# A change to a kernel

A Trainium2 kernel in Tile. Each change is traced through the code before it is run; then its result is given, and at the end why.

## The inputs

From the reference program:

~~~python
kernel_name = 'mk_conv_preact_d2_conv_nhwc128_61e03d'
~~~

The reference program's inputs, by name, type and shape:

~~~text
x: float32 [32, 56, 56, 128]
L0_conv_rpb_table: float32 [169, 4]
L0_conv_w_qkv: float32 [384, 128]
L0_conv_w_proj: float32 [128, 128]
L0_conv_b_proj: float32 [128]
L1_conv_w0: float32 [128, 128, 32]
L1_conv_w1: float32 [128, 128, 32]
L1_conv_W1: float32 [128, 512]
L1_conv_b1: float32 [512]
L1_conv_W2: float32 [512, 128]
L1_conv_b2: float32 [128]
~~~

## The kernel

This version passes the check below.

~~~python
from contextlib import ExitStack
import numpy as np
import concourse.bass as bass
import concourse.tile as tile
from concourse import mybir
from concourse._compat import with_exitstack
F32 = mybir.dt.float32
AF = mybir.ActivationFunctionType
ALU = mybir.AluOpType
AX = mybir.AxisListType
P = 128
S = 56
C = 128
WS = 7
SS = 3
NH = 4
HD = C // NH
WT = WS * WS
NWR = S // WS
RT = WS * S
NT = S * S
NM = 32
FF = 512
NF = FF // P
TC = 2 * S
NCH = NT // TC
NG = NT // (8 * S)
GT = 8 * S
NL = 4 * S
JP = 64
HB = 512
HALVES = (slice(0, P // 2), slice(P // 2, P))
SQRT_S = float(np.sqrt(float(S)))
QS = HD ** (-0.5)
FF_GROUPS = (HB, HB, HB, HB, HB, 320, 256)
FF_AT = (8, 9, 10, 12, 13, 14, 15)
KB = 32
CONV_BEGIN = NWR + 3
@with_exitstack
def swin_fourier_kernel(
    ctx: ExitStack,
    tc: tile.TileContext,
    x: bass.AP,
    rpb_rev: bass.AP,
    w_qkv_t: bass.AP,
    w_proj_t: bass.AP,
    b_proj: bass.AP,
    w0: bass.AP,
    w1: bass.AP,
    W1: bass.AP,
    b1: bass.AP,
    W2: bass.AP,
    b2: bass.AP,
    shift_mask: bass.AP,
    group_avg: bass.AP,
    dct: bass.AP,
    idct_w: bass.AP,
    idct_h: bass.AP,
    out: bass.AP,
):
    nc = tc.nc
    NB = x.shape[0]
    const = ctx.enter_context(tc.tile_pool(name="const", bufs=1))
    big = ctx.enter_context(tc.tile_pool(name="big", bufs=1))
    work = ctx.enter_context(tc.tile_pool(name="work", bufs=2))
    small = ctx.enter_context(tc.tile_pool(name="small", bufs=2))
    psum = ctx.enter_context(tc.tile_pool(name="psum", bufs=2, space=bass.MemoryType.PSUM))
    dram = ctx.enter_context(tc.tile_pool(name="dram", bufs=2, space=bass.MemoryType.DRAM))
    def bank(tag, bufs):
        return psum.tile([P, HB], F32, tag=tag, name=tag, bufs=bufs)
    def attn_bank():
        return bank("pa", 4)
    def conv_bank():
        return bank("pc", 4)
    def chunks_of(t, b, n0, n1):
        tok = t[b].rearrange("h w c -> (h w) c")
        wrap = (S - SS) // 2
        if n0 < wrap:
            e = min(n1, wrap)
            part = tok[SS * S + n0 * TC : SS * S + e * TC].rearrange("(n p) c -> p n c", p=TC)
            yield n0, e, slice(0, TC), part
        if n0 <= wrap < n1:
            yield wrap, wrap + 1, slice(0, S), t[b, S - 1].unsqueeze(1)
            yield wrap, wrap + 1, slice(S, TC), t[b, 0].unsqueeze(1)
        if n1 > wrap + 1:
            a = max(n0, wrap + 1)
            t0 = (2 * a + SS) % S * S
            part = tok[t0 : t0 + (n1 - a) * TC].rearrange("(n p) c -> p n c", p=TC)
            yield a, n1, slice(0, TC), part
    def halved(dst, lhsT, rhs, start=True, stop=True):
        for p in range(0, dst.shape[0], P // 2):
            ps = slice(p, min(p + P // 2, dst.shape[0]))
            nc.tensor.matmul(dst[ps], lhsT=lhsT[:, ps], rhs=rhs, start=start, stop=stop)
    def load_tokens(im, i):
        n0, n1 = WS * i // 2, WS * (i + 1) // 2
        t = work.tile([TC, 4, C], F32, tag="xr", name="xr", bufs=2)
        for a, e, p, src in chunks_of(x, im.b, n0, n1):
            nc.sync.dma_start(t[p, a - n0 : e - n0], src)
        im.xr[i] = t
    def add_bias(im, i):
        n = WS * (i + 1) // 2 - WS * i // 2
        piece = im.xr[i][:, :n]
        nc.gpsimd.tensor_tensor(
            piece, piece, bproj.unsqueeze(1).to_broadcast([TC, n, C]), ALU.add
        )
    HW = S // 2
    def load_columns_of(dst, b, k, w0, w1, both=False):
        rows = slice(k * (S - KB), k * (S - KB) + KB)
        for cb in range(C // KB):
            cs = slice(cb * KB, (cb + 1) * KB)
            (nc.scalar if both and cb % 2 else nc.sync).dma_start(dst[cs], x[b, rows, w0:w1, cs])
    def load_quarter(b, k, u):
        t = work.tile([P, HW, KB], F32, tag="xin", name="xin", bufs=1)
        load_columns_of(t, b, k, u * HW, (u + 1) * HW)
        return t
    xins = {}
    for k in range(2):
        first = big.tile([P, NM * S + JP - S], F32, tag="y", name="xin_first", bufs=2)
        first = first[:, : S * KB].rearrange("p (w c) -> p w c", w=S)
        load_columns_of(first, 0, k, 0, S, True)
        for u in range(2):
            xins[0, k, u] = first[:, u * HW : (u + 1) * HW]
    x1 = big.tile([TC, NCH, C], F32, tag="x1", name="x1")
    FIRST = ("gavg", "wqkv", "bproj")
    def const_load(shape, src, name):
        t = const.tile(shape, F32, tag=name, name=name)
        (nc.scalar if name in FIRST else nc.sync).dma_start(t, src)
        return t
    gavg = const_load([P, P], group_avg, "gavg")
    wqkv = const_load([P, 3 * C], w_qkv_t, "wqkv")
    wproj = const_load([P, C], w_proj_t, "wproj")
    bproj = const_load([TC, C], b_proj.partition_broadcast(TC), "bproj")
    rpb = work.tile([P, 4, C], F32, tag="zT", name="rpb").rearrange("p n c -> p (n c)")
    rpb = rpb[:, : NH * WT].rearrange("p (h y x) -> p h y x", h=NH, y=WS)
    nc.vector.memset(rpb, 0.0)
    span = 2 * WS - 1
    with nc.allow_non_contiguous_dma(reason="relative position bias, once"):
        cols = work.tile([P, 4, C], F32, tag="zT", name="rpb_cols").rearrange("p n c -> p (n c)")
        cols = cols[:WS, : NH * span * WS].rearrange("p (h y x) -> p h y x", h=NH, y=span)
        for ix in range(WS):
            src = bass.AP(
                rpb_rev.tensor, rpb_rev.offset + WS - 1 - ix, [[span, NH * span], [1, WS]]
            )
            (nc.scalar if ix % 2 else nc.sync).dma_start(
                cols[ix : ix + 1].rearrange("p h y x -> p (h y) x"), src.unsqueeze(0)
            )
        for iy in range(WS):
            nc.sync.dma_start(
                rpb[iy * WS : (iy + 1) * WS], cols[:, :, WS - 1 - iy : span - iy]
            )
    nc.sync.dma_start(rpb[JP : JP + WT], rpb[0:WT])
    mask_sb = work.tile([P, 4, C], F32, tag="res", name="mask").rearrange("p n c -> p (n c)")
    mask_sb = mask_sb[:, : 4 * WT].rearrange("p (r k j) -> p r k j", r=2, k=2)
    nc.vector.memset(mask_sb, 0.0)
    for hh in range(2):
        rows = slice(hh * JP, hh * JP + WT)
        for k, src in enumerate((shift_mask[:, 0, 0:WT], shift_mask[:, 2, JP : JP + WT])):
            nc.sync.dma_start(mask_sb[rows, :, k], src.rearrange("r p j -> p r j"))
    NP = NWR // 2
    bm = const.tile([P, 2, 2, NP, 2, WT], F32, tag="bm", name="bm")
    nc.gpsimd.memset(bm, 0.0)
    rpb_f = rpb.rearrange("p (t u) y x -> p t u (y x)", u=2)
    def bias_and_mask(engine, r, t, half):
        rows = slice(half * JP, half * JP + WT)
        for k, p0, p1 in ((0, 0, NP - half), (1, NP - half, NP)):
            for p in range(p0, p1):
                engine.tensor_tensor(
                    bm[rows, r, t, p],
                    rpb_f[rows, t],
                    mask_sb[rows, r, k].unsqueeze(1).to_broadcast([WT, 2, WT]),
                    ALU.add,
                )
    for t in range(2):
        for half in range(2):
            bias_and_mask(nc.vector, 0, t, half)
    dct_w = const_load([TC, 2 * NM], dct, "dct_w")
    dct_h = const.tile([TC, 2 * NM], F32, tag="dct_h", name="dct_h")
    for r in range(0, TC, S):
        nc.sync.dma_start(dct_h[r : r + S - SS], dct[r + SS : r + S])
        nc.sync.dma_start(dct_h[r + S - SS : r + S], dct[r : r + SS])
    idctw = const.tile([P, 2 * S], F32, tag="idctw", name="idctw")
    idcth = const.tile([P, S, 2], F32, tag="idcth", name="idcth")
    def back_weights(li):
        if li == 0:
            nc.gpsimd.memset(idctw, 0.0)
            nc.gpsimd.memset(idcth, 0.0)
        with nc.allow_non_contiguous_dma(reason="constant, once"):
            for blk in range(4 * li, 4 * li + 4):
                ls = slice(blk * NM // 2, (blk + 1) * NM // 2)
                modes = slice(blk // 2 * NM + blk % 2, (blk // 2 + 1) * NM, 2)
                nc.sync.dma_start(idctw[ls], idct_w[modes, li * 2 * S : (li + 1) * 2 * S])
                src = idct_h.rearrange("p (h r) -> p h r", r=4)[modes, :, 2 * li : 2 * li + 2]
                nc.sync.dma_start(idcth[ls, : S - SS], src[:, SS:])
                nc.sync.dma_start(idcth[ls, S - SS :], src[:, :SS])
    w1sb = const.tile([P, NM, C], F32, tag="w1sb", name="w1sb")
    w0sb = const.tile([P, NM, C], F32, tag="w0sb", name="w0sb")
    def mix_weights(k):
        dst, src = ((w1sb, w1), (w0sb, w0))[k // 4]
        m = slice(k % 4 * NM // 4, (k % 4 + 1) * NM // 4)
        nc.gpsimd.memset(dst[:, m.start, :1], 0.0)
        nc.sync.dma_start(dst[:, m], src[:, m])
    wff1 = const.tile([P, FF], F32, tag="wff1", name="wff1")
    b1sb = const.tile([P, NF], F32, tag="b1sb", name="b1sb")
    wff2 = const.tile([P, NF, C], F32, tag="wff2", name="wff2")
    b2sb = const.tile([P, C], F32, tag="b2sb", name="b2sb")
    def ff_weights():
        nc.sync.dma_start(wff1, W1)
        nc.sync.dma_start(b1sb, b1.rearrange("(f p) -> p f", p=P))
        nc.sync.dma_start(wff2, W2.rearrange("(f p) o -> p f o", p=P))
        nc.sync.dma_start(b2sb, b2.partition_broadcast(P))
    mhalf = const.tile([P, 1], F32, tag="mhalf", name="mhalf")
    nc.gpsimd.memset(mhalf, -0.5)
    gmean = const.tile([TC, P], F32, tag="gmean", name="gmean")
    nc.gpsimd.memset(gmean, 1.0 / (4 * NT))
    k_sb = big.tile([P, 2, NWR, WT], F32, tag="k", name="k")
    heads = const.tile([P, 2], F32, tag="heads", name="heads")
    nc.vector.memset(heads, 0.0)
    for h in range(NH):
        nc.vector.memset(heads[h * HD : (h + 1) * HD, h % 2 : h % 2 + 1], 1.0)
    q_sb = big.tile([P, RT + JP - WT], F32, tag="q", name="q")
    nc.gpsimd.memset(q_sb, 0.0)
    v_sb = [big.tile([P, NP, C], F32, tag=f"v{i}", name=f"v{i}") for i in range(3)]
    a_sb = [big.tile([P, NH, NP, WT], F32, tag=f"a{i}", name=f"a{i}") for i in range(2)]
    blocks = [
        big.tile([P, 2, NH * NP, KB], F32, tag=f"blocks{i}", name=f"blocks{i}") for i in range(2)
    ]
    for t in blocks:
        nc.gpsimd.memset(t, 0.0)
    class Image:
        pass
    def image_begin(b):
        im = Image()
        im.b = b
        im.half, im.xw, im.xr, im.eT = {}, {}, {}, {}
        return im
    ROWS = (KB, KB + SS)
    def turn_quarter(im, k, u):
        slot = WS * ROWS[k]
        if u == 0:
            im.half[k] = big.tile(
                [P, NWR * WS * ROWS[1] + JP - WT], F32, tag="xw", name="xw", bufs=3
            )
            nc.gpsimd.memset(im.half[k][:, NWR * slot : NWR * slot + JP - WT], 0.0)
        slots = im.half[k][:, : NWR * slot].rearrange("p (j h s) -> p s j h", j=NWR, s=WS)
        slots = slots[:, :, :, :KB]
        xin = xins.pop((im.b, k, u)).rearrange("p (m s) c -> p s m c", s=WS)
        m0, m1 = u * NP, (u + 1) * NP
        nc.vector.transpose(slots[:, : WS - SS, m0:m1], xin[:, SS:])
        if u == 0:
            nc.vector.transpose(slots[:, WS - SS :, NWR - 1], xin[:, :SS, 0])
            nc.vector.transpose(slots[:, WS - SS :, : NP - 1], xin[:, :SS, 1:])
        else:
            nc.vector.transpose(slots[:, WS - SS :, m0 - 1 : m1 - 1], xin[:, :SS])
            if k:
                a, b = (
                    t[:, : NWR * WS * n].rearrange("p (j h s) -> p j h s", j=NWR, s=WS)
                    for t, n in zip((im.half[0], im.half[1]), ROWS)
                )
                nc.vector.tensor_copy(b[:, :, KB:], a[:, :, :SS])
        im.first = (SS * WS, WS * WS)
        windows = im.half[k][:, : NWR * slot].rearrange("p (j t) -> p j t", j=NWR)
        for i in range(NP):
            t0 = im.first[k] + i * WT
            im.xw[NP * k + i] = windows[:, :, t0 : t0 + WT]
    def row_stats(im, i):
        if i == 0:
            im.st = small.tile([P, NWR, 6], F32, tag="st0", name="st0", bufs=2)
        nc.vector.bn_stats(im.st[:, i], im.xw[i])
    stat = const.tile([P, C // 4], F32, tag="stat", name="stat")
    nc.vector.memset(stat, 0.0)
    def image_norm(im):
        GR = C // 16
        def average(out, src):
            sums = small.tile([P, GR], F32, tag="gsums", name="gsums", bufs=2)
            nc.vector.tensor_reduce(
                sums, src.rearrange("p (g c) -> p g c", c=4), axis=AX.X, op=ALU.add
            )
            nc.vector.tensor_scalar(
                out.rearrange("p (g c) -> p g c", c=4),
                sums.unsqueeze(2).to_broadcast([P, GR, 4]),
                0.25,
                None,
                ALU.mult,
            )
        nc.vector.bn_aggr(stat[:, 0:2], im.st)
        turned = small.tile([P, 32], F32, tag="turned", name="turned", bufs=2)
        nc.vector.transpose(turned, stat)
        mean = small.tile([P, 2, 32], F32, tag="gmeans", name="gmeans", bufs=2)
        average(mean[:, 0], turned)
        yield
        nc.vector.tensor_tensor(turned, turned, mean[:, 0], ALU.subtract)
        nc.vector.tensor_tensor(turned, turned, turned, ALU.mult)
        average(mean[:, 1], turned)
        back = small.tile([P, 2, 32], F32, tag="back", name="back", bufs=2)
        nc.vector.transpose(
            back.rearrange("p k c -> p (k c)"), mean.rearrange("p k c -> p (k c)")
        )
        gm = back[:, 0, 0:1]
        im.mean = small.tile([P, 1], F32, tag="mean0", name="mean0")
        nc.vector.tensor_scalar(im.mean, gm, -1.0, None, ALU.mult)
        ve = small.tile([P, 1], F32, tag="ve", name="ve")
        nc.vector.scalar_tensor_tensor(
            out=ve, in0=back[:, 0, 1:2], scalar=1e-5, in1=back[:, 1, 0:1], op0=ALU.add, op1=ALU.add
        )
        rstd = small.tile([P, 1], F32, tag="rstd0", name="rstd0")
        nc.gpsimd.tensor_tensor(rstd, ve, mhalf, ALU.pow)
        im.w = work.tile([P, 3 * C], F32, tag="wn", name="wn")
        im.bias = small.tile([P, 5], F32, tag="bqkv", name="bqkv")
        yield
        nb = small.tile([P, 1], F32, tag="nb0", name="nb0")
        nc.vector.scalar_tensor_tensor(
            out=nb, in0=gm, scalar=-1.0, in1=rstd, op0=ALU.mult, op1=ALU.mult
        )
        nc.scalar.mul(im.w, wqkv, rstd)
        yield
        pb = attn_bank()
        halved(pb[:, 0:1], wqkv[:, 2 * C :], nb)
        nc.vector.tensor_copy(im.bias[:, 2:3], pb[:, 0:1])
        yield
    def attn_qk(im, i):
        def product(part):
            p = attn_bank()
            w = im.w[:, part * C : (part + 1) * C]
            halved(p[:, :RT].rearrange("p (j t) -> p j t", t=WT), w, im.xw[i])
            if i == 0:
                halved(p[:, RT : RT + 1], w, im.mean)
            return p
        pq = product(0)
        if i == 0:
            nc.scalar.mul(im.bias[:, 0:1], pq[:, RT : RT + 1], QS)
        nc.scalar.activation(
            q_sb[:, :RT], pq[:, :RT], AF.Identity, bias=im.bias[:, 0:1], scale=QS
        )
        pk = product(1)
        if i == 0:
            for u in range(2):
                nc.scalar.mul(
                    im.bias[:, 3 + u : 4 + u], pk[:, RT : RT + 1], heads[:, u : u + 1]
                )
        for u in range(2):
            nc.scalar.activation(
                k_sb[:, u],
                pk[:, :RT].rearrange("p (w j) -> p w j", j=WT),
                AF.Identity,
                bias=im.bias[:, 3 + u : 4 + u],
                scale=heads[:, u : u + 1],
            )
    def attn_v(im, i, r):
        pv = attn_bank()
        for w in range(NWR):
            t0 = w * WS * ROWS[i // NP] + im.first[i // NP] + i % NP * WT
            nc.tensor.matmul(
                pv[HALVES[w % 2], w // 2 * C : (w // 2 + 1) * C],
                lhsT=im.half[i // NP][:, t0 : t0 + JP],
                rhs=im.w[:, 2 * C : 3 * C],
                start=True,
                stop=True,
            )
        nc.scalar.copy(v_sb[r % 3].rearrange("j p c -> j (p c)"), pv)
    def attn_scores(im, i, r):
        q, a = q_sb, a_sb[r % 2]
        ps = [attn_bank(), attn_bank()]
        for pr in range(NP):
            for hp in range(2):
                cs = HALVES[hp]
                for e in range(2):
                    w = 2 * pr + e
                    nc.tensor.matmul(
                        ps[hp][HALVES[e], pr * 2 * WT : (pr + 1) * 2 * WT],
                        lhsT=q[cs, w * WT : w * WT + JP],
                        rhs=k_sb[cs, :, w],
                        start=True,
                        stop=True,
                    )
        for hp in range(2):
            nc.vector.tensor_tensor(
                a[:, 2 * hp : 2 * hp + 2, :, 0:WT].rearrange("p u w j -> p w u j"),
                ps[hp][:, :RT].rearrange("p (w u j) -> p w u j", u=2, j=WT),
                bm[:, i // (NWR - 1), hp],
                ALU.add,
            )
    def attn_max(r):
        a3 = a_sb[r % 2].rearrange("p t w j -> p (t w) j")
        mx = small.tile([P, 2 * NWR], F32, tag="mx", name="mx")
        nc.vector.tensor_reduce(mx, a3, axis=AX.X, op=ALU.max)
        nc.gpsimd.tensor_tensor(
            a3, a3, mx.unsqueeze(2).to_broadcast([P, 2 * NWR, WT]), ALU.subtract
        )
    def attn_exp(r):
        a2 = a_sb[r % 2].rearrange("p t w j -> p (t w j)")
        nc.scalar.activation(a2, a2, AF.Exp)
    def attn_recip(r):
        a3 = a_sb[r % 2].rearrange("p t w j -> p (t w) j")
        sm = small.tile([P, 2 * NWR], F32, tag="sm", name="sm")
        nc.vector.tensor_reduce(sm, a3, axis=AX.X, op=ALU.add)
        rs = small.tile([P, 2 * NWR], F32, tag="rs", name="rs")
        nc.vector.reciprocal(rs, sm)
        return rs
    def attn_divide(r, rs):
        a3 = a_sb[r % 2].rearrange("p t w j -> p (t w) j")
        dst = blocks[r % 2]
        lo, hi = (slice(0, KB), slice(KB, JP)), (slice(JP, JP + KB), slice(JP + KB, P))
        halves = [(slice(0, P), slice(0, P), k, k) for k in range(2)]
        for a, b in (lo, hi):
            halves += [(a, b, 1, 0), (b, a, 0, 1)]
        for to, src, k, kb in halves:
            n = (KB, WT - KB)[kb]
            nc.gpsimd.tensor_tensor(
                dst[to, k, :, :n],
                a3[src, :, kb * KB : kb * KB + n],
                rs[src].unsqueeze(2).to_broadcast([src.stop - src.start, 2 * NWR, n]),
                ALU.mult,
            )
    def attn_transpose(im, i, r):
        eT = work.tile([P, NH * NP, JP], F32, tag="eT", name="eT")
        nc.vector.transpose(eT.rearrange("p t (k j) -> p k t j", k=2), blocks[r % 2])
        im.eT[i] = eT
    def attn_values(im, i, r):
        v = v_sb[r % 3]
        po = [attn_bank(), attn_bank()]
        HALF = RT // 2
        po4 = [p[:, :HALF].rearrange("p (r n s) -> p n r s", r=WS, s=WS) for p in po]
        eT = im.eT.pop(i)
        for pr in range(NP):
            for h in range(NH):
                for u in range(2):
                    ks = slice(u * JP, u * JP + WT)
                    nc.tensor.matmul(
                        po4[u][h * HD : (h + 1) * HD, pr],
                        lhsT=v[ks, pr, h * HD : (h + 1) * HD],
                        rhs=eT[ks, h * NP + pr, :WT],
                        start=True,
                        stop=True,
                    )
        if i % 2 == 0:
            im.oT = work.tile([P, 2 * RT], F32, tag="oT", name="oT")
        oT = im.oT
        oTr = oT[:, i % 2 * RT : (i % 2 + 1) * RT].rearrange("p (r x) -> p r x", x=S)
        for u in range(2):
            src = po[u][:, :HALF].rearrange("p (r f x) -> p r f x", r=WS, f=NP)
            n = NP - u
            dst = bass.AP(
                oTr.tensor,
                oTr[:, :, SS + u * WS :].offset,
                [oTr.ap[0], [S, WS], [2 * WS, n], [1, WS]],
            )
            parts = [(dst, src[:, :, :n])]
            if u:
                parts += [
                    (oTr[:, :, S - WS + SS :], src[:, :, n, : WS - SS]),
                    (oTr[:, :, 0:SS], src[:, :, n, WS - SS :]),
                ]
            for d, f in parts:
                if u:
                    nc.vector.tensor_scalar(d, f, im.bias[:, 2:3], None, ALU.add)
                else:
                    nc.scalar.activation(d, f, AF.Identity, bias=im.bias[:, 2:3])
    def attn_project(im, i):
        if i == 0:
            im.scr = dram.tile([S, S, C], F32, tag="scr", name="scr", bufs=2)
        oT = im.oT
        n0, n1 = WS * i // 2, WS * (i + 1) // 2
        base = i // 2 * WS
        pp = attn_bank()
        for n in range(n0, n1):
            halved(
                pp[:TC, (n - n0) * C : (n - n0 + 1) * C],
                oT[:, (n - base) * TC : (n - base + 1) * TC],
                wproj,
            )
        piece = x1[:, n0:n1]
        nc.vector.tensor_tensor(
            piece,
            pp[:TC, : (n1 - n0) * C].rearrange("p (n c) -> p n c", c=C),
            im.xr[i][:, : n1 - n0],
            ALU.add,
        )
        nc.sync.dma_start(
            im.scr[2 * n0 : 2 * n1].rearrange("(n r) w c -> (r w) n c", r=2), piece
        )
    def attn_sums(im, i):
        n0, n1 = WS * i // 2, WS * (i + 1) // 2
        piece = x1[:, n0:n1]
        if i == 0:
            im.part = small.tile([TC, NWR, 2, C // 4], F32, tag="part", name="part", bufs=1)
            im.tot = small.tile([TC, 2, C // 4], F32, tag="tot", name="tot")
        nc.vector.tensor_reduce(
            im.part[:, i, 0],
            piece.rearrange("p n (g c) -> p g n c", c=4),
            axis=AX.XY,
            op=ALU.add,
        )
        sq = im.xr.pop(i)[:, : n1 - n0]
        nc.scalar.activation(sq, piece, AF.Square)
        nc.vector.tensor_reduce(
            im.part[:, i, 1],
            sq.rearrange("p n (g c) -> p g n c", c=4),
            axis=AX.XY,
            op=ALU.add,
        )
    def add_sums(im, i):
        if i:
            nc.gpsimd.tensor_tensor(
                im.tot, im.part[:, 0] if i == 1 else im.tot, im.part[:, i], ALU.add
            )
    def fourier_stats(im):
        pg = attn_bank()
        for k, t in enumerate((im.tot, im.part[:, NWR - 1])):
            t = t.rearrange("p k g -> p (k g)")
            halved(pg[:, : C // 2], gmean, t, start=(k == 0), stop=(k == 1))
        own = small.tile([P, 2, C // 4], F32, tag="own", name="own", bufs=1)
        nc.vector.scalar_tensor_tensor(
            out=own,
            in0=pg[:, : C // 2].rearrange("p (k g) -> p k g", k=2),
            scalar=4.0,
            in1=gavg.rearrange("p (g c) -> p g c", c=4)[:, :, 0]
            .unsqueeze(1)
            .to_broadcast([P, 2, C // 4]),
            op0=ALU.mult,
            op1=ALU.mult,
        )
        ms = small.tile([P, 2], F32, tag="ms", name="ms")
        nc.vector.tensor_reduce(ms, own, axis=AX.X, op=ALU.add)
        nm2 = small.tile([P, 1], F32, tag="nm2", name="nm2")
        nc.vector.scalar_tensor_tensor(
            out=nm2, in0=ms[:, 0:1], scalar=-1.0, in1=ms[:, 0:1], op0=ALU.mult, op1=ALU.mult
        )
        ve = small.tile([P, 1], F32, tag="ve1", name="ve1")
        nc.vector.scalar_tensor_tensor(
            out=ve, in0=nm2, scalar=1e-5, in1=ms[:, 1:2], op0=ALU.add, op1=ALU.add
        )
        rstd = small.tile([P, 1], F32, tag="rstd1", name="rstd1")
        nc.gpsimd.tensor_tensor(rstd, ve, mhalf, ALU.pow)
        im.rstd = rstd
        yield
        shift = small.tile([P, 1], F32, tag="shift", name="shift")
        nc.vector.scalar_tensor_tensor(
            out=shift, in0=ms[:, 0:1], scalar=-SQRT_S, in1=rstd, op0=ALU.mult, op1=ALU.mult
        )
        im.shift = shift
        yield
    CH = 7
    def transform(im, width, g):
        if g == 0:
            y = big.tile([P, NM * S + JP - S], F32, tag="y", name="y", bufs=2)
            nc.gpsimd.memset(y[:, NM * S :], 0.0)
            if width:
                im.yw = y
            else:
                im.yh = y
        y = im.yw if width else im.yh
        if width:
            tok = x1[:, CH * g : CH * (g + 1)]
        else:
            tok = im.cols.pop(g)
        dct_sb = dct_w if width else dct_h
        py = conv_bank()
        for c in range(CH):
            for hs in HALVES:
                nc.tensor.matmul(
                    py[hs, c * 2 * NM : (c + 1) * 2 * NM],
                    lhsT=tok[:, c, hs],
                    rhs=dct_sb,
                    start=True,
                    stop=True,
                )
        y = y[:, : NM * S].rearrange("p (k s) -> p k s", s=S)
        nc.scalar.mul(
            y[:, :, 2 * CH * g : 2 * CH * (g + 1)].rearrange("p k (n r) -> p k n r", r=2),
            py[:, : 2 * CH * NM].rearrange("p (n k r) -> p k n r", k=NM, r=2),
            im.rstd,
        )
        if g == NCH // CH - 1:
            nc.scalar.activation(y[:, 0], y[:, 0], AF.Identity, bias=im.shift)
    def load_columns(im, g):
        t = work.tile([TC, CH, C], F32, tag="htok", name="htok", bufs=2)
        src = im.scr.rearrange("h (n r) c -> r h n c", r=2)
        for r in range(2):
            nc.sync.dma_start(t[r * S : (r + 1) * S], src[r, :, CH * g : CH * (g + 1)])
        im.cols[g] = t
    def mix(im, width, g):
        y, wmix = (im.yw, w0sb) if width else (im.yh, w1sb)
        if g == 0:
            im.zscr[width] = dram.tile([S, 2, NM // 2, C], F32, tag="zscr", name="zscr", bufs=3)
        pz = conv_bank()
        for c in range(4):
            for u in range(2):
                k = 8 * g + 2 * c + u
                nc.tensor.matmul(
                    pz[u * JP : (u + 1) * JP, c * C : (c + 1) * C],
                    lhsT=y[:, k * S : k * S + JP],
                    rhs=wmix[:, k],
                    start=True,
                    stop=True,
                )
        z = work.tile([P, 4, C], F32, tag="z", name="z", bufs=3)
        nc.scalar.copy(z.rearrange("p k c -> p (k c)"), pz)
        for u in range(2):
            nc.sync.dma_start(
                im.zscr[width][:, u, 4 * g : 4 * g + 4], z[u * JP : u * JP + S]
            )
    LINES = [(l, min(16, S - l)) for l in range(0, S, 16)]
    def load_modes(im, width, g):
        l0, n = LINES[g]
        zT = work.tile([P, 4, C], F32, tag="zT", name="zT", bufs=2)
        nc.sync.dma_start(
            zT[:, : n // 4],
            im.zscr[width][l0 : l0 + n].rearrange("(m r) u k c -> (r u k) m c", r=4),
        )
        im.zT[width, g] = zT
    def modes_back(im, width, g):
        if not width and g == 0:
            im.xf = big.tile([P, S, S], F32, tag="xf", name="xf", bufs=2)
        zT = im.zT.pop((width, g))
        idct = idctw if width else idcth.rearrange("p h r -> p (h r)")
        l0, n = LINES[g]
        nch = n // 4
        px = [conv_bank(), conv_bank()]
        for c in range(nch):
            for li, ls in enumerate(HALVES):
                for hs in HALVES:
                    nc.tensor.matmul(
                        px[li][hs, c * 2 * S : (c + 1) * 2 * S],
                        lhsT=zT[ls, c, hs],
                        rhs=idct[ls, :],
                        start=True,
                        stop=True,
                    )
        for li in range(2):
            src = px[li][:, : nch * 2 * S]
            if width:
                dst = im.xf[:, l0 : l0 + n].rearrange("p (c l r) w -> p l c (r w)", l=2, r=2)
                nc.vector.tensor_tensor(
                    dst[:, li], src.rearrange("p (c m) -> p c m", c=nch), dst[:, li], ALU.add
                )
            else:
                dst = im.xf[:, :, l0 : l0 + n].rearrange("p h (c l r) -> p l c h r", l=2, r=2)
                nc.scalar.copy(dst[:, li], src.rearrange("p (c h r) -> p c h r", c=nch, r=2))
    def ff_in(im, g):
        t0, n = sum(FF_GROUPS[:g]), FF_GROUPS[g]
        k, last = n // P, n % P
        xff = im.xf.rearrange("p r w -> p (r w)")
        scr_tok = im.scr.rearrange("h w c -> (h w) c")
        res = work.tile([P, 4, C], F32, tag="res", name="res")
        nc.sync.dma_start(
            res[:, :k], scr_tok[t0 : t0 + k * P].rearrange("(n p) c -> p n c", p=P)
        )
        if last:
            nc.sync.dma_start(res[:last, k], scr_tok[t0 + k * P : t0 + n])
        im.res = res
        im.hid = []
        for f in range(NF):
            ph = conv_bank()
            halved(ph[:, :n], wff1[:, f * P : (f + 1) * P], xff[:, t0 : t0 + n])
            hf = work.tile([P, HB], F32, tag="hid", name="hid", bufs=NF)
            nc.scalar.activation(hf[:, :n], ph[:, :n], AF.Relu, bias=b1sb[:, f : f + 1])
            im.hid.append(hf)
    def ff_bias(im, g):
        k, last = FF_GROUPS[g] // P, FF_GROUPS[g] % P
        for c0, c1, m in ((0, k, P), (k, k + 1, last)):
            if m:
                nc.gpsimd.tensor_tensor(
                    im.res[:m, c0:c1],
                    im.res[:m, c0:c1],
                    b2sb[:m].unsqueeze(1).to_broadcast([m, c1 - c0, C]),
                    ALU.add,
                )
    def ff_out(im, g):
        t0, n = sum(FF_GROUPS[:g]), FF_GROUPS[g]
        k, last = n // P, n % P
        res = im.res
        out_tok = out[im.b].rearrange("h w c -> (h w) c")
        chunks = [P] * k + ([last] if last else [])
        pf = conv_bank()
        for c, m in enumerate(chunks):
            for f in range(NF):
                halved(
                    pf[:m, c * C : (c + 1) * C],
                    im.hid[f][:, c * P : c * P + m],
                    wff2[:, f],
                    start=(f == 0),
                    stop=(f == NF - 1),
                )
        parts = [(0, k, P), (k, k + 1, last)]
        if im.b == NB - 1 and g == len(FF_GROUPS) - 1:
            parts = [(c, c + 1, m) for c, m in enumerate(chunks)]
        for c0, c1, m in parts:
            if m:
                nc.vector.tensor_tensor(
                    res[:m, c0:c1],
                    pf[:m, c0 * C : c1 * C].rearrange("p (n c) -> p n c", c=C),
                    res[:m, c0:c1],
                    ALU.add,
                )
        c = 0
        while c < len(chunks):
            m = chunks[c]
            o = t0 + c * P + SS * S
            if o < NT < o + m:
                nc.sync.dma_start(out_tok[o:NT], res[: NT - o, c])
                nc.sync.dma_start(out_tok[: o + m - NT], res[NT - o : m, c])
                c += 1
                continue
            e = c + 1
            while len(parts) == 2 and e < len(chunks) and chunks[e] == m and (o >= NT or o + (e + 1 - c) * m <= NT):
                e += 1
            o %= NT
            nc.sync.dma_start(
                out_tok[o : o + (e - c) * m].rearrange("(n p) c -> p n c", p=m), res[:m, c:e]
            )
            c = e
    images = {}
    def row(r):
        return (images[r // NWR], r % NWR) if 0 <= r < NB * NWR else (None, 0)
    def fourier(cycle):
        b, c = divmod(cycle - CONV_BEGIN, NWR)
        return [(images[b - k], c + k * NWR) for k in (1, 0) if 0 <= b - k < NB]
    def back_groups(c):
        if c in (5, 6, 7, 8):
            return [(c >= 7, (c + 1) % 2 * 2 + j) for j in range(2)]
        return []
    def load_back(cycle):
        for im, c in fourier(cycle):
            for width, g in back_groups(c):
                load_modes(im, width, g)
    def start_stats(im):
        im.stats = fourier_stats(im)
        im.cols, im.zT, im.zscr = {}, {}, {}
        next(im.stats)
    def load_first(cycle):
        for im, c in fourier(cycle):
            if c == 0:
                load_columns(im, 0)
                load_columns(im, 1)
    def divide(cycle):
        if row(cycle - 1)[0]:
            attn_divide(cycle - 1, attn_recip(cycle - 1))
    def turn(cycle):
        im, i = row(cycle - 2)
        if im:
            attn_transpose(im, i, cycle - 2)
    def next_tokens(cycle):
        im, i = row(cycle - 2)
        if im:
            load_tokens(im, i)
    def tokens_bias(cycle):
        im, i = row(cycle - 3)
        if im:
            add_bias(im, i)
    def halves_first(cycle):
        begins = [im for im, c in fourier(cycle) if c == 0]
        last, j = row(cycle - 4)
        tokens_bias(cycle)
        divide(cycle)
        if last and cycle > CONV_BEGIN:
            attn_sums(last, j)
        next_tokens(cycle)
        im, i = row(cycle)
        if im:
            attn_qk(im, i)
        if cycle % NWR == 0:
            norm_step(cycle)
        if cycle % NWR == NWR - 1:
            norm_step(cycle)
        for im, c in fourier(cycle):
            if c in FF_AT:
                ff_in(im, FF_AT.index(c))
        for im in begins:
            start_stats(im)
    def behind_max(cycle):
        if cycle % NWR == NWR - 1:
            norm_step(cycle)
        turn(cycle)
        for im, c in fourier(cycle):
            if c == 0:
                next(im.stats, None)
            if c in FF_AT:
                ff_bias(im, FF_AT.index(c))
        last, j = row(cycle - 4)
        if last and j < NWR - 1:
            add_sums(last, j)
        next_groups(cycle)
    def has_ff(cycle):
        return any(c in FF_AT for _, c in fourier(cycle))
    def half_columns(cycle, rest=False):
        for im, c in fourier(cycle):
            if rest and c != 3:
                continue
            if c == 0:
                next(im.stats, None)
                for g in range(4):
                    transform(im, True, g)
            elif c in (1, 2):
                for g in (2 * c - 2, 2 * c - 1):
                    transform(im, False, g)
                    if c == 1:
                        load_columns(im, g + 2)
            elif c == 3:
                for g in range(2):
                    mix(im, False, g + 2 * rest)
            elif c in (4, 5):
                for g in (2 * c - 8, 2 * c - 7):
                    mix(im, True, g)
    def quarters(cycle):
        def back():
            for im, c in fourier(cycle):
                for width, g in back_groups(c):
                    modes_back(im, width, g)
        if not has_ff(cycle):
            back()
        im, i = row(cycle)
        if im:
            attn_scores(im, i, cycle)
        if has_ff(cycle):
            back()
    def eighths(cycle):
        im, i = row(cycle - 3)
        if im:
            attn_values(im, i, cycle - 3)
    def norm_step(cycle):
        b = (cycle + 1) // NWR
        if b < NB:
            im = images[b]
            if not hasattr(im, "norm"):
                im.norm = image_norm(im)
            next(im.norm)
    def next_steps(cycle):
        b, i = divmod(cycle, NWR)
        steps = {
            int(b == 0): ((0, 0), ()),
            1 + int(b == 0): ((0, 1), ()),
            4: ((1, 0), (0, 1, 2)),
            5: ((1, 1), (3, 4, 5)),
            6: (None, (6, 7)),
        }
        return (b + 1, *steps.get(i, (None, ()))) if b + 1 < NB else (b + 1, None, ())
    def next_groups(cycle):
        b, quarter, rows = next_steps(cycle)
        if quarter:
            turn_quarter(images[b], *quarter)
        for j in rows:
            row_stats(images[b], j)
    def last_out(cycle):
        for im, c in fourier(cycle):
            if c in FF_AT:
                ff_out(im, FF_AT.index(c))
    def halves_last(cycle):
        im, i = row(cycle)
        if im:
            attn_v(im, i, cycle)
        if has_ff(cycle):
            half_columns(cycle)
        half_columns(cycle, True)
        load_back(cycle + 1)
        next_begin(cycle)
        load_first(cycle)
        if cycle % NWR == NWR - 1:
            norm_step(cycle)
        if row(cycle)[0]:
            attn_exp(cycle)
        im, j = row(cycle - 3)
        if im:
            last_out(cycle)
            attn_project(im, j)
    def next_begin(cycle):
        b, quarter, _ = next_steps(cycle + 1)
        if quarter:
            if quarter == (0, 0):
                images[b] = image_begin(b)
            xins[(b, *quarter)] = load_quarter(b, *quarter)
    def first_rows(cycle):
        im, i = row(cycle)
        if im:
            attn_qk(im, i)
        if cycle:
            attn_exp(cycle - 1)
        im3, i3 = row(cycle - 3)
        if im3:
            attn_values(im3, i3, cycle - 3)
        tokens_bias(cycle)
        divide(cycle)
        turn(cycle)
        if im:
            attn_scores(im, i, cycle)
            attn_max(cycle)
        if im3:
            attn_project(im3, i3)
        for _ in range(3 if cycle == NWR - 1 else cycle in (0, NWR)):
            norm_step(cycle)
        last, j = row(cycle - 4)
        if last:
            attn_sums(last, j)
            add_sums(last, j)
        next_tokens(cycle)
        if im:
            attn_v(im, i, cycle)
        if cycle in (4, 5):
            for half in range(2):
                bias_and_mask(nc.gpsimd, 1, cycle - 4, half)
        next_begin(cycle)
        next_groups(cycle)
        if 1 < cycle < 10:
            mix_weights(cycle - 2)
        if cycle in (6, 7):
            back_weights(cycle - 6)
        if cycle == 8:
            ff_weights()
        if cycle == CONV_BEGIN - 1:
            attn_sums(im3, i3)
            attn_exp(cycle)
    ET = mybir.EngineType
    with tc.manual_schedule(engines={ET.PE, ET.Activation, ET.DVE, ET.Pool}):
        images[0] = image_begin(0)
        for k in range(2):
            for u in range(2):
                turn_quarter(images[0], k, u)
            for i in range(NP * k, NP * k + NP):
                row_stats(images[0], i)
        for _ in range(3):
            norm_step(-1)
        for cycle in range(NB * NWR + CONV_BEGIN + FF_AT[-1] - NWR + 1):
            if cycle < CONV_BEGIN:
                first_rows(cycle)
                continue
            halves_first(cycle)
            if not row(cycle - 3)[0]:
                behind_max(cycle)
                half_columns(cycle)
                half_columns(cycle, True)
                load_first(cycle)
                last_out(cycle)
                quarters(cycle)
                load_back(cycle + 1)
                continue
            if not has_ff(cycle):
                half_columns(cycle)
            eighths(cycle)
            quarters(cycle)
            if row(cycle)[0]:
                attn_max(cycle)
            behind_max(cycle)
            halves_last(cycle)
def _constants():
    inner, edge = np.zeros(WS, np.int64), (np.arange(WS) >= WS - SS).astype(np.int64)
    mask = np.zeros((2, 3, P, WT), np.float32)
    for r, rows in enumerate((inner, edge)):
        for s in range(3):
            for half in range(2):
                cols = edge if (s == 2 and half == 1) else inner
                region = (2 * rows[:, None] + cols[None, :]).reshape(-1)
                m = np.where(region[:, None] != region[None, :], -100.0, 0.0)
                mask[r, s, half * JP : half * JP + WT] = m
    gavg = np.kron(np.eye(C // 4), np.full((4, 4), 0.25)).astype(np.float32)
    n = np.arange(S)
    d = np.cos(np.pi * (n[None, :] + 0.5) * np.arange(NM)[:, None] / S) * np.sqrt(2.0 / S)
    d[0] = np.sqrt(1.0 / S)
    two, four = np.eye(2), np.eye(4)
    dct = np.einsum("rq,kw->rwkq", two, d).reshape(TC, 2 * NM)
    idct_w = np.einsum("rq,kw->rkqw", four, d).reshape(4 * NM, NL)
    idct_h = np.einsum("rq,kh->rkhq", four, d).reshape(4 * NM, NL)
    out = {"shift_mask": mask, "group_avg": gavg, "dct": dct}
    out |= {"idct_w": idct_w, "idct_h": idct_h}
    return {k: np.ascontiguousarray(v, dtype=np.float32) for k, v in out.items()}
def kernel(**inputs):
    import concourse.bacc as _bacc
    from concourse.bass_utils import run_bass_kernel_spmd as _run
    x = np.asarray(inputs["x"])
    given = {
        "x": x,
        "rpb_rev": np.asarray(inputs["L0_conv_rpb_table"])[::-1].T,
        "w_qkv_t": np.asarray(inputs["L0_conv_w_qkv"]).T,
        "w_proj_t": np.asarray(inputs["L0_conv_w_proj"]).T,
        "b_proj": inputs["L0_conv_b_proj"],
        "w0": np.asarray(inputs["L1_conv_w0"]).transpose(0, 2, 1),
        "w1": np.asarray(inputs["L1_conv_w1"]).transpose(0, 2, 1),
        "W1": inputs["L1_conv_W1"],
        "b1": inputs["L1_conv_b1"],
        "W2": inputs["L1_conv_W2"],
        "b2": inputs["L1_conv_b2"],
    }
    given |= _constants()
    nc = _bacc.Bacc("TRN2", target_bir_lowering=False, num_devices=1)
    arrays, args = {}, []
    for name, a in given.items():
        a = np.ascontiguousarray(a)
        arrays[f"in_{name}_dram"] = a
        args.append(
            nc.dram_tensor(
                f"in_{name}_dram", a.shape, mybir.dt.from_np(a.dtype), kind="ExternalInput"
            ).ap()
        )
    args.append(nc.dram_tensor("out_0_dram", x.shape, F32, kind="ExternalOutput").ap())
    with tile.TileContext(nc) as tc:
        swin_fourier_kernel(tc, *args)
    r = _run(nc, [arrays], core_ids=[0])
    return r.results[0]["out_0_dram"]
~~~

## The check

Each version is built for the chip and then run in the instruction-level simulator with its race detector on. The run must end, and the outputs must be finite and agree with the reference within bounds. A version can fail by a data race, a semaphore race, a deadlock, NaN or inf, wrong values, a read of memory that it has not written, or a refusal by the build. The simulator fills memory that was never written with NaN and refuses most reads of bytes that still belong to an earlier tile. Tile gives a tile its slot at its first write; tiles of one tag take their slots in the order in which the code first writes them, while other ready work may be reordered; a deadlock over slots is found when the kernel is built.

## Change 1, to the kernel above

~~~diff
--- before.py
+++ after.py
@@ -217,8 +217,7 @@
     nc.vector.memset(heads, 0.0)
     for h in range(NH):
         nc.vector.memset(heads[h * HD : (h + 1) * HD, h % 2 : h % 2 + 1], 1.0)
-    q_sb = big.tile([P, RT + JP - WT], F32, tag="q", name="q")
-    nc.gpsimd.memset(q_sb, 0.0)
+    q_sb = big.tile([P, RT], F32, tag="q", name="q")
     v_sb = [big.tile([P, NP, C], F32, tag=f"v{i}", name=f"v{i}") for i in range(3)]
     a_sb = [big.tile([P, NH, NP, WT], F32, tag=f"a{i}", name=f"a{i}") for i in range(2)]
     blocks = [
@@ -366,8 +365,8 @@
                 for e in range(2):
                     w = 2 * pr + e
                     nc.tensor.matmul(
-                        ps[hp][HALVES[e], pr * 2 * WT : (pr + 1) * 2 * WT],
-                        lhsT=q[cs, w * WT : w * WT + JP],
+                        ps[hp][e * JP : e * JP + WT, pr * 2 * WT : (pr + 1) * 2 * WT],
+                        lhsT=q[cs, w * WT : (w + 1) * WT],
                         rhs=k_sb[cs, :, w],
                         start=True,
                         stop=True,
~~~

### Trace

1. The diff, hunk by hunk.
 - `q_sb` in pool `big`, tag `q`: free width drops from `RT + JP - WT` = 392 - ... with RT = 7·56 = 392, JP - WT = 15, so 407 becomes 392 floats. The `nc.gpsimd.memset(q_sb, 0.0)` is removed.
 - `attn_scores`: the output rows of each matmul change from `HALVES[e]` (0:64, 64:128) to `e * JP : e * JP + WT` (0:49, 64:113), in the PSUM tiles `ps[0]`, `ps[1]` of tag `pa`.
 - `attn_scores`: `lhsT` changes from `w * WT : w * WT + JP` (64 columns) to `w * WT : (w + 1) * WT` (49 columns).

2. Hunk 1: does a read of `q` now lack a writer? `attn_qk` writes `q_sb[:, :RT]`, all 128 partitions, columns 0 to 391. Reads in `attn_scores`: w = 0 takes 0:49, w = 3 takes 147:196, w = 7 takes 343:392. The last ends exactly at 392, inside the new width. The removed memset only covered columns 392 to 406 for the w = 7 overrun, which is gone. The `q` side closes.

3. Operand legality of the new matmul. `lhsT` is 64 partitions (`cs`) by 49 columns, `rhs` is `k_sb[cs, :, w]`, 2·49 = 98 columns, and the output is 49 partitions by 98 columns. Output starts are 0 and 64, both legal column-tile starts. Columns reach 4·98 = 392 floats, 1568 bytes, within a 2 KiB bank. Shapes agree.

4. Which rows of `ps` are written? For pr = 0: e = 0 writes rows 0:49 and e = 1 writes rows 64:113, in the same columns 0:98. For pr = 3 the same rows, columns 294:392. Over the whole loop rows 49 to 63 and 113 to 127 receive nothing in either tile. The Trainium skill (PSUM page) says that on inactive partitions of a written quadrant the bit is set but the data is untouched, so quadrant rounding supplies no bytes there.

5. Who reads those rows? The reader is `ps[hp][:, :RT].rearrange("p (w u j) -> p w u j", u=2, j=WT)`, added to `bm[:, i // (NWR - 1), hp]` into `a[:, 2 * hp : 2 * hp + 2, :, 0:WT]`. Its partition slice is still `:`, all 128 rows. So 30 rows by 392 columns of each `ps` tile are read without any write to that tile.

6. What lies in those bytes at cycle 0? Tag `pa` has 4 slots. The three `norm_step(-1)` calls stop at the third `yield`, before `pb = attn_bank()`. In `first_rows(0)`, `attn_qk` takes `pq` and `pk`, the first two; `row(-3)` gives no `attn_values`, and `divide` and `turn` do nothing. `attn_scores` then takes the third and fourth, `ps[0]` and `ps[1]`. The fourth step of the norm comes after it. Those two slots have had no earlier writer in this kernel, so rows 49:64 and 113:128 were never written and hold the simulator's NaN. At cycle 1 and later the slots rotate, and the same rows would belong to earlier `pa` tiles such as `pq` or `pv`.

7. Does some later line keep those rows out? `a` gets them on rows 49:64 and 113:128. `attn_max` reduces along the free axis on all rows, `attn_exp` covers all of `a`, and `attn_divide` copies whole 32-row blocks into `blocks`. The transpose turns rows 49 to 63 into columns 49 to 63 of `eT`, while `attn_values` reads only `eT[ks, h * NP + pr, :WT]`, columns 0 to 48. So output values would probably stay finite, but the unwritten read itself has already happened in the vector add.

8. Ordering elsewhere: the removed gpsimd memset had one consumer chain, the `q_sb` activation; with it gone, the activation still precedes the score matmuls through tracked dependencies on `q_sb`. The space change is a shrink of 60 bytes per partition. No race or deadlock arises from it.

9. Ranking. The certain fault, on every schedule and in the first cycle, is the full-partition read of `ps[hp]` whose rows 49:64 and 113:128 no matmul wrote. NaN in `a` is the consequence, later in line than the read. The forecast is a failure as a read of memory that was never written, with NaN on the way as the alternative report.

Verdict before the run: it reads memory that it has not written, or goes out of bounds (chance of passing: 4 in 100).

### Result

The version read memory that it had not written, or went out of bounds.

~~~text
RuntimeError: Attempt to read data for psum tensor pa_238 (id: 3) accessed memory that's partially uninitialized
~~~

## Trying a fix

Step 5 found this fault: `pa_238` carries the tag of the `ps` tiles, whose rows 49:64 and 113:128 the full-height add reads. The adds need only written rows; `a_sb` then needs one fill, since `attn_max`, `attn_exp` and `attn_divide` still cover all 128.

~~~diff
--- before.py
+++ after.py
@@ -224,5 +224,5 @@
         big.tile([P, 2, NH * NP, KB], F32, tag=f"blocks{i}", name=f"blocks{i}") for i in range(2)
     ]
-    for t in blocks:
+    for t in a_sb + blocks:
         nc.gpsimd.memset(t, 0.0)
     class Image:
@@ -373,10 +373,12 @@
                     )
         for hp in range(2):
-            nc.vector.tensor_tensor(
-                a[:, 2 * hp : 2 * hp + 2, :, 0:WT].rearrange("p u w j -> p w u j"),
-                ps[hp][:, :RT].rearrange("p (w u j) -> p w u j", u=2, j=WT),
-                bm[:, i // (NWR - 1), hp],
-                ALU.add,
-            )
+            for e in range(2):
+                rows = slice(e * JP, e * JP + WT)
+                nc.vector.tensor_tensor(
+                    a[rows, 2 * hp : 2 * hp + 2, :, 0:WT].rearrange("p u w j -> p w u j"),
+                    ps[hp][rows, :RT].rearrange("p (w u j) -> p w u j", u=2, j=WT),
+                    bm[rows, i // (NWR - 1), hp],
+                    ALU.add,
+                )
     def attn_max(r):
         a3 = a_sb[r % 2].rearrange("p t w j -> p (t w) j")
~~~

Each add now reads exactly the rows and columns the matmuls wrote. The padding rows of both `a_sb` tiles start at 0; subtracting their maximum gives 0 and the exponential gives 1, on every reuse, with sum 49, so they stay finite. They end in `eT` columns 49 to 63, which `attn_values` skips. No tile is added. The remaining risk is an untested operand form or a dependency among the extra adds, which is small. Chance of passing: 92 in 100.

The patched version passed the check.

The run confirms that adds limited to the written rows, together with filled `a_sb` tiles, pass; the patched version was not run on a chip, and neither hunk was tested alone. The patch cures the fault at the cost of two more adds per row of windows and two setup fills. "They end in `eT` columns 49 to 63" is incomplete: the padding rows also reach partitions 49:64 and 113:128 of `eT`, outside `ks`. Clearing each `ps` tile before its matmuls would be another place for the repair.

## Why change 1 failed

The rule comes from the checker: a vector add's read needs every byte it covers written through the tile that it reads. The Trainium skill (PSUM page) agrees that a matmul leaves the data of inactive partitions in a written quadrant untouched. Before the change, 64 columns of `lhsT` into `HALVES[e]` filled every row.

On a chip (not run) the code keeps stale rows out of the output: they end in columns 49:64 or partitions outside `ks` of `eT`, which `attn_values` skips. Only the checker objects.

The trace in hindsight. The forecast was right. Step 5 decided it, with step 4 naming the unwritten rows and step 6 the unwritten slots; the result fits all three, though the message names no rows and no cycle. Step 2 is false in "The removed memset only covered columns 392 to 406": `nc.gpsimd.memset(q_sb, 0.0)` covered columns 0 to 406, and only 392 to 406 were left standing after the activation. Step 8 is false in "had one consumer chain, the `q_sb` activation": the activation overwrote 0:392, and the reader of the remaining zeros was the old w = 7 `lhsT`, columns 343 to 406. Step 7 is incomplete in "The transpose turns rows 49 to 63 into columns 49 to 63": the first `attn_divide` copy also leaves those rows in columns 17:32 of `blocks` plane 0, so they reach partitions 49:64 of `eT` as well. None of these touches the finding. The result settles step 9's alternative: the read was refused before any NaN report. The patched version's pass agrees that the narrowed `q_sb` needed no repair, as step 2 concluded.

To carry over. When a matmul's stationary slice and output rows are narrowed to drop padding, compare the rows now written with the partition slice of every later PSUM read, and find who writes the difference first.
